# A change to a kernel

A Trainium2 kernel in raw Bass. Each change is traced through the code before it is run; then its result is given, and at the end why.

## The inputs

From the reference program:

~~~python
kernel_name = 'mk_adj_ffn_d1_adj_r2_77c9ef'
~~~

The reference program's inputs, by name, type and shape:

~~~text
x: float32 [10000, 128]
adj: float32 [10000, 10000]
L0_gnn_item_feat: float32 [10000, 128]
L0_gnn_W_item: float32 [128, 128]
L0_gnn_b_item: float32 [128]
L0_gnn_W_user: float32 [128, 128]
L0_gnn_b_user: float32 [128]
L0_ffn_W_gat: float32 [128, 16]
L0_ffn_att_src: float32 [4, 4]
L0_ffn_att_dst: float32 [4, 4]
L0_ffn_b_gat: float32 [16]
L0_ffn_ln_gamma: float32 [16]
L0_ffn_ln_beta: float32 [16]
L0_ffn_W1: float32 [4, 128, 256]
L0_ffn_b1: float32 [4, 256]
L0_ffn_W2: float32 [4, 256, 128]
L0_ffn_b2: float32 [4, 128]
L0_ffn_edge_index: int32 [2, 524288]
~~~

## The kernel

This version passes the check below. Parts that the changes do not touch are left out, as marked.

~~~python
from contextlib import ExitStack
import concourse.bass as bass
from concourse import mybir
ALU = mybir.AluOpType
ACT = mybir.ActivationFunctionType
F32 = mybir.dt.float32
BF16 = mybir.dt.bfloat16
I32 = mybir.dt.int32
AX_X = mybir.AxisListType.X
P = 128
SRC_BITS = 14
LO_BITS = 7
# ... lines 13 to 57 left out
def adj_ffn_kernel(nc, x, adj, item_feat, W_item, b_item, W_user, b_user, W_gat, att_src, att_dst, b_gat,
                   ln_gamma, ln_beta, W1, b1, W2, b2, edge_index, out):
    N, D = x.shape
    NI = item_feat.shape[0]
    E = edge_index.shape[1]
    HEADS, EXP = att_src.shape
# ... lines 64 to 66 left out
    BATCH = 512
    NB = -(-N // BATCH)
# ... lines 69 to 73 left out
    RES = NI - KT * P
# ... lines 75 to 79 left out
    CHUNKS = LOADS
    assert sum(CHUNKS) == KT
    COFF = [sum(CHUNKS[:c]) for c in range(len(CHUNKS))]
    NCH = len(CHUNKS)
    PER = NCH // NLD
# ... lines 85 to 87 left out
    assert NLD % NRAW == 0 and NCH % NT == 0
    EC = E // P
    HC = EC // 2
    VH = 736
    VC = 2 * VH
    UC = 480
    NBLK = NB * BATCH // P
    TPB = 6
    CAP = TPB * P
    HG = 8
    PARTS = 3
    TRI = 3
    NTRI = BATCH // P * TPB // TRI
    ROWS_AS = NTRI * PARTS * HEADS
    TINY = float(2.0 ** -126)
    OUT_OF_LIST = 131072
# ... lines 104 to 109 stand in the diff
    SHARE = 4096
    MOST = 2000
    ROUND = float(3 * 2 ** 22)
    assert NBLK % 2 == 0 and MOST + UC < SHARE and MOST > CAP
    assert VC % (2 * HG) == 0 and HIST_N % 2 == 0 and HIST_LAST > 0
    lists = nc.dram_tensor("edge_lists", [NBLK * CAP, 1], I32).ap()
    lanes_dram = nc.dram_tensor("edge_lanes", [NBLK, CAP], BF16).ap()
    with ExitStack() as ctx:
        def sb(name, shape, dt=F32):
            return ctx.enter_context(nc.sbuf_tensor(name, shape, dt))
        def pb(name, shape, dt=F32):
            return ctx.enter_context(nc.psum_tensor(name, shape, dt))
# ... lines 122 to 128 stand in the diff
        onesb = sb("onesb", [PARTS, P], BF16)
        clamp_count = sb("clamp_count", [P, NBLK])
        left_count = sb("left_count", [P, 1], I32)
        source = sb("source", [P, NBLK * TPB], I32)
        pass_one = ctx.enter_context(ExitStack())
        def hsb(name, shape, dt=F32):
            return pass_one.enter_context(nc.sbuf_tensor(name, shape, dt))
# ... lines 136 to 143 left out
        def psb(name, shape, dt=F32):
            return prep.enter_context(nc.sbuf_tensor(name, shape, dt))
        def psem(name):
            return prep.enter_context(nc.semaphore(name))
        edge_x = psb("edge_x", [P, HC], I32)
        edge_y = psb("edge_y", [P, HC], I32)
        bufA = psb("bufA", [P, HC], I32)
        bufB = psb("bufB", [P, HC], I32)
        bufC = psb("bufC", [P, HC], I32)
        valid = psb("valid", [P, VC], I32)
        codeB = psb("codeB", [P, VC], I32)
# ... lines 155 to 163 stand in the diff
        base = psb("base", [P, NBLK])
        both = psb("both", [P, PAIRS])
        hist_ps = prep.enter_context(nc.psum_tensor("hist_ps", [P, NBLK], F32))
        base_ps = prep.enter_context(nc.psum_tensor("base_ps", [P, NBLK], F32))
        s_ld = psem("edges_loaded")
        s_free = psem("edge_buffers_free")
        s_ldy = psem("second_destinations_loaded")
        s_ldx = psem("second_sources_loaded")
# ... lines 172 to 177 stand in the diff
        s_base = psem("bases_ready")
        s_left = psem("leftover_ready")
        s_leftp = psem("leftover_summed")
        s_slot = psem("slots_ready")
        e_halves = edge_index.rearrange("a (p h c) -> a h p c", p=P, h=2)
        def prep_steps(dve, v):
            n = [0]
            def step(ins, width=0):
                n[0] += 1
                ins.then_inc(s_prep, 1)
                yield 0.1 + width / 960.0
                dve.wait_ge(s_prep, n[0])
            def compact(key, shift, length, spare, marks):
                for bit in compact_stages(length):
                    m = length - bit
                    yield from step(v.tensor_scalar(marks, shift, bit, None, ALU.bitwise_and), length / 2)
                    yield from step(v.scalar_tensor_tensor(out=spare, in0=marks, scalar=0.0, in1=shift,
                                                           op0=ALU.is_equal, op1=ALU.mult), length)
                    yield from step(v.copy_predicated(spare[:, 0:m], marks[:, bit:length], shift[:, bit:length]), m)
                    yield from step(v.copy_predicated(key[:, 0:m], marks[:, bit:length], key[:, bit:length]), m)
                    spare, shift = shift, spare
            invalid, holes = bufA[:, :].bitcast(F32), bufB[:, :].bitcast(F32)
            for h, (code, src) in enumerate(((edge_x, edge_y), (edge_y, edge_x))):
# ... lines 201 to 206 left out
                yield from step(v.scalar_tensor_tensor(out=bufC[:, :], in0=invalid, scalar=0.0, in1=holes,
                                                       op0=ALU.is_equal, op1=ALU.mult), HC)
# ... lines 209 to 222 left out
            dst_i, work, live_i, clamped_i, loose_i = (t[:, 0:VC] for t in (bufA, bufB, bufC, edge_x, edge_y))
# ... lines 224 to 227 left out
            yield from step(v.tensor_scalar(work, valid[:, :], (1 << SRC_BITS) - 1, None, ALU.bitwise_and), VC / 2)
            yield from step(v.scalar_tensor_tensor(out=clamped, in0=work, scalar=float(N - 1), in1=live,
                                                   op0=ALU.is_ge, op1=ALU.mult), VC)
            yield from step(v.scalar_tensor_tensor(out=loose, in0=work, scalar=float(N - 1), in1=live,
                                                   op0=ALU.is_lt, op1=ALU.mult), VC)
# ... lines 233 to 243 stand in the diff
            yield from step(v.tensor_scalar(fixed, loose, 0.0, None, ALU.is_equal), VC / 2)
            yield from step(v.tensor_tensor_scan(holes2, fixed, fixed, 0.0, ALU.add, ALU.max), VC)
            yield from step(v.tensor_tensor(shift2, loose, holes2, ALU.mult), VC)
            yield from step(v.tensor_scalar(nval[:, 2:3], holes2[:, VC - 1:VC], -1.0, float(VC), ALU.mult, ALU.add))
            yield from step(v.tensor_copy(codeB[:, :], valid[:, :]), VC / 2)
            yield from compact(codeB[:, :], shift2, VC, dst_i, marks2)
# ... lines 250 to 317 left out
        with setup:
            def ssb(name, shape, dt=F32):
                return setup.enter_context(nc.sbuf_tensor(name, shape, dt))
            def sem(name):
                return setup.enter_context(nc.semaphore(name))
# ... lines 323 to 328 left out
            att = ssb("att", [P, 2, HE])
            att_w = ssb("att_w", [P, 2, HE])
            tr_ps = [setup.enter_context(nc.psum_tensor(f"items_tr{k}", [P, 4, P], F32)) for k in range(2)]
            h_ps = [setup.enter_context(nc.psum_tensor(f"items_h{k}", [P, 4, P], F32)) for k in range(2)]
            empties = ssb("empties", [P, NBLK * TPB], I32)
            s_pool = sem("pool_step")
            s_dve = sem("vector_step")
            s_empty = sem("lists_emptied")
            s_w = sem("weights_loaded")
            s_items = sem("items_loaded")
            s_wt = sem("weights_transposed")
            s_wtc = sem("weights_copied")
            s_itr = sem("items_transposed")
            s_itc = sem("items_copied")
            s_hmm = sem("items_projected")
# ... lines 344 to 348 left out
            def _(sp):
# ... lines 350 to 354 left out
                sp.dma_start(bias_user[:, :], b_user.unsqueeze(1)).then_inc(s_w, 16)
                sp.dma_start(w_rows[:, 0:HE], W_gat).then_inc(s_w, 16)
                for k, a in enumerate((att_src, att_dst)):
# ... lines 358 to 367 left out
            def _(pool):
                nc.gpsimd.iota(empties[:, :], [[0, NBLK * TPB]], base=EMPTY, channel_multiplier=0).then_inc(s_pool, 1)
                nc.gpsimd.iota(iota_col[:, :], [[1, VH]], base=0, channel_multiplier=0,
                               allow_small_or_imprecise_dtypes=True).then_inc(s_pool, 1)
                nc.gpsimd.iota(iota_blk[:, :], [[1, NBLK]], base=P, channel_multiplier=0,
# ... lines 373 to 379 stand in the diff
                nc.gpsimd.memset(ones[:, :], 1.0).then_inc(s_pool, 1)
                nc.gpsimd.memset(ident[:, :], 0.0).then_inc(s_pool, 1)
                nc.gpsimd.memset(identb[:, :], 0.0).then_inc(s_pool, 1)
                pool.wait_ge(s_pool, 9)
                for m, v in ((ident, 1.0), (identb, 1.0)):
                    nc.gpsimd.affine_select(out=m[:, :], in_=m[:, :], compare_op=ALU.not_equal, fill=v, base=0,
# ... lines 386 to 392 stand in the diff
                for k in range(PARTS):
                    pool.wait_ge(s_pool, 14 + k)
                    nc.gpsimd.affine_select(out=part_sel[:, :, :, :], in_=part_sel[:, :, :, :],
                                            compare_op=ALU.not_equal, fill=1.0, base=-HEADS * k,
                                            pattern=[[-PARTS * HEADS, NTRI], [-1, HEADS], [0, P]],
                                            channel_multiplier=1).then_inc(s_pool, 1)
# ... lines 399 to 401 left out
                for n, quad in enumerate(QUADS):
# ... lines 403 to 405 left out
                    else:
                        w = len(quad)
                        nc.gpsimd.tensor_tensor(h_items[:, quad[0]:quad[0] + w, :], h_items[:, quad[0]:quad[0] + w, :],
                                                bias_item[:, :].unsqueeze(1).broadcast_to([P, w, D]), ALU.add)
            @block.tensor
            def _(pe):
# ... lines 412 to 417 left out
                def turn(n):
                    if n >= 2:
                        pe.wait_ge(s_itc, n - 1)
                    if QUADS[n] == "rest":
                        mm = nc.tensor.transpose(tr_ps[n % 2][:, 0, 0:RES], items_rest[:, :], ident[0:RES, 0:RES])
                    else:
                        for k, b in enumerate(QUADS[n]):
                            mm = nc.tensor.transpose(tr_ps[n % 2][:, k, :], items[:, b, :], ident[:, :])
                    mm.then_inc(s_itr, 1)
                turn(0)
                for n, quad in enumerate(QUADS):
# ... lines 429 to 434 left out
                    for k in range(1 if quad == "rest" else len(quad)):
                        mm = nc.tensor.matmul(h_ps[n % 2][0:m, k, :], items_t[:, n % 2, k, 0:m], w_itemT[:, :],
                                              start=(k == 0), stop=True, skip_group_check=True)
                    mm.then_inc(s_hmm, 1)
# ... lines 439 to 465 left out
            def _(dve):
                n = [0]
                v = nc.vector
                def link(ins):
                    n[0] += 1
                    ins.then_inc(s_dve, 1)
# ... lines 472 to 482 left out
        with one:
            def osb(name, shape, dt=F32):
                return one.enter_context(nc.sbuf_tensor(name, shape, dt))
            def sem(name):
                return one.enter_context(nc.semaphore(name))
# ... lines 488 to 510 left out
            r_ps = one.enter_context(nc.psum_tensor("r_ps", [P, 4, P], F32))
            y_ps = one.enter_context(nc.psum_tensor("y_ps", [P, 4, P], F32))
            row_ps = one.enter_context(nc.psum_tensor("row_ps", [P, 4, ROW], F32))
# ... lines 514 to 545 left out
            def wait(eng, s, value):
                if not isinstance(value, int) or value > 0:
                    eng.wait_ge(s, value)
            def wait_alone(eng, s, value):
                wait(eng, s, value)
                if not isinstance(value, int):
                    eng.nop().then_inc(s_past, 1)
            def batches(eng, body, tail=None):
                for i in range(3):
                    body(i, i % 2)
                with eng.Fori(0, (NB - 4) // 2) as k:
                    body(k * 2 + 3, 1)
                    body(k * 2 + 4, 0)
                body(NB - 1, 1)
                if tail is not None:
                    tail(NB, 0)
# ... lines 562 to 574 left out
            def load_span(eng, i, c, quads):
                nb = LOADS[c]
                wait_alone(eng, s_turn, turned_before(i, c))
                for q in quads:
                    c0 = QW * q + 32 * LOFF[c]
                    load_rows(eng, i, raw[32 * q:32 * q + 32, c % NRAW, 0:GR * 32 * nb].rearrange(
                        "p (g w) -> p g w", g=GR), slice(c0, c0 + 32 * nb), s_raw[c % NRAW])
# ... lines 582 to 599 left out
            def _(sp):
                def body(i, par):
                    last = isinstance(i, int) and i == NB - 1
                    n_rows = LAST_ROWS if last else BATCH
                    u0 = i * BATCH
                    def rows_of(t, n, i):
                        at = i * BATCH
                        return t[at:at + n, :] if isinstance(at, int) else t[bass.ds(at, n), :]
                    if isinstance(i, int) and i == 0:
                        sp.wait_ge(s_zero, 1)
                    wait_alone(sp, s_x1, i - 1)
                    whole_x, over_x = divmod(n_rows, P)
                    sp.dma_start(xt[:, par, 0:whole_x, :],
                                 rows_of(x, whole_x * P, i).rearrange("(t p) f -> p t f", p=P)).then_inc(s_x[par], 16)
                    if over_x:
                        sp.dma_start(xt[0:over_x, par, whole_x, :], x[u0 + whole_x * P:u0 + n_rows, :]
                                     ).then_inc(s_x[par], 16)
                    wait_alone(sp, s_turnr, i)
                    load_rows(sp, i, raw_rest[:, :, 0:RES], slice(KT * P, NI), s_rawr)
                    for c in range(NLD):
                        load_span(sp, i, c, (0, 1))
                batches(sp, body)
            @block.tensor
            def _(pe):
# ... lines 624 to 631 stand in the diff
                    pe.wait_ge(s_relu, i)
                    wait(pe, s_x1, i - 1)
                    for k in range(4):
                        mm = nc.tensor.transpose(r_ps[:, k, :], rT[:, k * P:(k + 1) * P], ident[:, :])
                    mm.then_inc(s_rt, 1)
                def turn_y(i):
                    pe.wait_ge(s_y, i)
                    wait(pe, s_ytc, i - 1)
                    for k in range(4):
                        mm = nc.tensor.transpose(y_ps[:, k, :], y[:, k, :], ident[:, :])
                    mm.then_inc(s_yt, 1)
                def project(i):
                    pe.wait_ge(s_ytc, i)
                    wait(pe, s_rowc, i - 1)
                    for k in range(4):
                        mm = nc.tensor.matmul(row_ps[:, k, :], yT[:, k * P:(k + 1) * P], w_rows[:, :],
                                              start=(k == 0), stop=True, skip_group_check=True)
                    mm.then_inc(s_row, 1)
                def body(i, par, hist=None):
                    first = isinstance(i, int) and i == 0
                    cols = LAST_COLS if isinstance(i, int) and i == NB - 1 else BATCH
                    wait(pe, s_relu, i - 1)
                    pe.wait_ge(s_turnr, i + 1)
                    nc.tensor.matmul(acc[par][:, 0:cols], h_rest[:, :], turned_rest[0:RES, 0:cols // 32, :], start=True, stop=False,
                                     skip_group_check=True).then_inc(s_mmr, 1)
                    for c, nb in enumerate(CHUNKS):
                        pe.wait_ge(s_turn, i * NCH + c + 1)
                        t = turned[:, c % NT, 0:GR * 32 * nb].rearrange("p (g b r) -> p g b r", g=GR, b=nb)
                        for b in range(nb):
                            mm = nc.tensor.matmul(acc[par][:, 0:cols], h_items[:, COFF[c] + b, :], t[:, 0:cols // 32, b, :],
                                                  start=False, stop=False, skip_group_check=True)
                        mm.then_inc(s_mm, 1)
                        if hist is not None:
                            histogram(*hist, c)
                        if c == 2 and not first:
                            turn_r(i)
                        if c == 5:
                            pe.wait_ge(s_u, i + 1)
                            wait(pe, s_utc, i)
                            for k in range(4):
                                mm = nc.tensor.transpose(u_ps[:, k, :], u[:, k, :], ident[:, :])
                            mm.then_inc(s_ut, 1)
                        if c == 10 and not first:
                            turn_y(i)
                        if c == 12 and not first:
                            project(i)
                    pe.wait_ge(s_utc, i + 1)
                    nc.tensor.matmul(acc[par][:, 0:cols], w_userT[:, :], uT[:, 0:cols], start=False, stop=True,
                                     skip_group_check=True).then_inc(s_wu, 1)
                def tail(i, par):
                    turn_r(i)
                    turn_y(i)
                    project(i)
                for i in range(3):
                    body(i, i % 2)
                with pe.Fori(0, (BASE_AFTER - 2) // 2) as k:
                    body(k * 2 + 3, 1)
                    body(k * 2 + 4, 0)
                pe.wait_ge(s_tot, 1)
                nc.tensor.matmul(base_ps[:, :], tri[:, :], tot[:, :], start=True, stop=True).then_inc(s_base, 1)
                with pe.Fori(0, (HIST_FROM - 1 - BASE_AFTER) // 2) as k:
# ... lines 693 to 704 stand in the diff
            @block.scalar
            def _(act):
                def relu(i, par):
                    act.wait_ge(s_wu, i)
                    wait(act, s_rt, i - 1)
                    nc.scalar.activation(rT[:, :], acc[par][:, :], ACT.Relu, bias=bias_user[:, 0:1]).then_inc(s_relu, 1)
                def root(which, value):
                    act.wait_ge(s_var, value)
                    nc.scalar.activation(dev[:, which, :], meanvar[:, which, :, 1], ACT.Sqrt).then_inc(s_dev, 1)
                def normalize(dst, src, which, value):
                    act.wait_ge(s_inv, value)
                    for k in range(4):
                        ins = nc.scalar.activation(dst[:, k, :], src[:, k, :], ACT.Identity,
                                                   bias=shift[:, which, k:k + 1], scale=rdev[:, which, k:k + 1])
                    return ins
                def turn_out(i):
# ... lines 721 to 725 left out
                    act.dma_start(yT_dram[i - 1] if isinstance(i, int) else
# ... lines 727 to 729 left out
                    wait(act, s_rowst[par], half(i - 1, par) * 16)
                    nc.scalar.activation(rows[:, par, :, :], row_ps[:, :, :], ACT.Copy).then_inc(s_rowc, 1)
                    act.wait_ge(s_rowc, i)
                    act.dma_start(dram_rows(table, i), rows[:, par, :, :]).then_inc(s_rowst[par], 16)
                def dram_rows(t, i):
# ... lines 735 to 775 stand in the diff
                    act.wait_ge(s_x1, i)
                    act.dma_start(dram_rows(x1_dram, i), x1[:, 1, :, :]).then_inc(s_x1st[1], 16)
                    turn_out(i)
                    rows_out(i, 1)
                    for k in range(2):
# ... lines 781 to 787 stand in the diff
                at = [0, 0]
                def link(ins):
                    at[1] += 1
                    ins.then_inc(s_dve, 1)
                    dve.wait_ge(s_dve, at[0] + at[1])
                def spread(src, which):
                    for k in range(4):
                        ins = v.bn_stats(stats[:, which, k, :], src[:, k, :])
                    at[1] += 1
                    ins.then_inc(s_dve, 1)
                    wait_alone(dve, s_dve, at[0] + at[1])
                    for k in range(4):
                        ins = v.bn_aggr(meanvar[:, which, k, :], stats[:, which, k, :])
                    link(ins)
                    v.tensor_scalar(meanvar[:, which, :, 1], meanvar[:, which, :, 1], LN_EPS, None,
                                    ALU.add).then_inc(s_var, 1)
                def invert(which, value):
                    dve.wait_ge(s_dev, value)
# ... lines 806 to 808 left out
                def x1_stats(i, par):
                    dve.wait_ge(s_rt, i)
                    wait(dve, s_x1st[par], half(i - 1, par) * 16)
                    ins = v.tensor_tensor(x1[:, par, :, :], r_ps[:, :, :], xt[:, par, :, :], ALU.add)
                    ins.then_inc(s_x1, 1)
                    dve.wait_ge(s_x1, i)
                    spread(x1[:, par, :, :], 1)
                def onehots(g0, n, c):
                    for idx in range(c * n // NCH, (c + 1) * n // NCH):
# ... lines 818 to 825 stand in the diff
                going = [True]
                def prepare(i):
                    if going[0] or i > BASE_AFTER:
                        going[0] = run_prep(prep_chain, RANK_US if i > BASE_AFTER else PREP_US)
                def body(i, par, hist=None):
                    first = isinstance(i, int) and i == 0
                    at[0], at[1] = (0, 0) if first else ((i - 1) * 6 + 3, 0)
                    last = isinstance(i, int) and i == NB - 1
# ... lines 834 to 840 left out
                    for c, nb in enumerate(CHUNKS):
                        n = (LAST_COLS if last else BATCH) * nb
                        wait(dve, s_mm, i * NCH + c - NT + 1)
# ... lines 844 to 864 left out
                def tail(i, par):
                    at[0], at[1] = (NB - 1) * 6 + 3, 0
                    x1_stats(i, 1)
                    invert(1, i * 2)
                    dve.wait_ge(s_lists, 32)
                    v.tensor_scalar(source[:, :], source[:, :], (1 << SRC_BITS) - 1, None, ALU.bitwise_and)
                    link(v.tensor_scalar(list_rows, list_rows, SRC_BITS, None, ALU.logical_shift_right))
# ... lines 872 to 877 stand in the diff
                for i in range(HIST_FROM):
                    body(i, i % 2)
                    if i == BASE_AFTER and going[0]:
                        going[0] = run_prep(prep_chain, 1e9)
                run_prep(prep_chain, 1e9)
                with dve.Fori(0, (NB - 1 - HIST_FROM) // 2) as k:
                    body(k * 2 + HIST_FROM, 1, (k * (2 * HIST_N), HIST_N))
                    body(k * 2 + HIST_FROM + 1, 0, (k * (2 * HIST_N) + HIST_N, HIST_N))
                body(NB - 1, 1, ((NB - 1 - HIST_FROM) * HIST_N, HIST_LAST))
                tail(NB, 0)
# ... lines 888 to 891 left out
        HALVES = FF // P
# ... lines 893 to 898 left out
        NX = 4
# ... lines 900 to 902 left out
        NHB = 3
# ... lines 904 to 908 left out
        with two:
            def tsb(name, shape, dt=F32):
                return two.enter_context(nc.sbuf_tensor(name, shape, dt))
            def sem(name):
                return two.enter_context(nc.semaphore(name))
# ... lines 914 to 968 left out
            turn_ps = two.enter_context(nc.psum_tensor("turned_ps", [P, TP8 * P], BF16))
            hid_ps = two.enter_context(nc.psum_tensor("hid", [P, BATCH], F32))
            out_ps = two.enter_context(nc.psum_tensor("experts", [P, EXP, D], F32))
# ... lines 972 to 1019 left out
            def _(sp):
# ... lines 1021 to 1048 left out
                sp.dma_start(b2_row[:, :], b2.rearrange("e f -> (e f)").unsqueeze(0)).then_inc(s_b2r, 16)
# ... lines 1050 to 1060 left out
                for k in range(NX):
                    over = 16 if k == (NB - 1) % NX and LAST_ROWS % P else 0
                    sp.wait_ge(s_outst[k], (NB - k + NX - 1) // NX * 16 + over)
# ... lines 1064 to 1075 left out
            def _(pe):
                def turn_as(i):
# ... lines 1078 to 1080 left out
                    for k in range(TRI):
                        mm = nc.tensor.transpose(turn_ps[0:ROWS_AS, k * P:(k + 1) * P],
                                                 as_cut[:, k, :, :, :].rearrange("p u a h -> p (u a h)"), identb[:, :])
                    mm.then_inc(s_tp, 1)
                def turn_hot(i, k):
# ... lines 1086 to 1090 left out
                    for t in range(TP8):
                        mm = nc.tensor.transpose(turn_ps[:, t * P:(t + 1) * P], hotT[:, i % 2, k * TP8 + t, :],
                                                 identb[:, :])
                    mm.then_inc(s_ht, 1)
# ... lines 1095 to 1102 left out
                def spread_am(i):
# ... lines 1104 to 1106 left out
                    for t in range(UT):
                        for a in range(PARTS):
                            mm = nc.tensor.matmul(am_ps[:, t, :], hotT[:, i % 2, t, :], am_cut[:, t // TPB, a, :],
                                                  start=(t == 0 and a == 0), stop=(a == PARTS - 1),
                                                  skip_group_check=True)
                    mm.then_inc(s_ame, 1)
                def gather_sum(i):
                    pe.wait_ge(s_cut, (i + 1) * PARTS)
                    pe.wait_ge(s_htc, (i + 1) * NTP)
                    for t in range(UT):
                        mm = nc.tensor.matmul(agg_ps[:, t // TPB, :, :], hot[:, i % 2, t, :], pay_cut[:, t, :, :],
                                              start=(t == 0), stop=(t % TPB == TPB - 1), skip_group_check=True)
                    mm.then_inc(s_agg, 1)
# ... lines 1120 to 1128 left out
                def layer2(i, b, experts):
# ... lines 1130 to 1137 left out
                    for e in experts:
                        for k in range(HALVES):
                            mm = nc.tensor.matmul(out_ps[:, e, :], hidden[:, i % NHB, e * HALVES + k, b * P:(b + 1) * P],
                                                  w2_sb[:, e, k, :], start=False, stop=(k == HALVES - 1),
                                                  skip_group_check=True)
                    if experts[-1] == EXP - 1:
                        mm.then_inc(s_ex, 1)
                def body(i):
# ... lines 1146 to 1216 left out
            def _(act):
# ... lines 1218 to 1246 left out
                def mask(i, k):
# ... lines 1248 to 1251 left out
                    nc.scalar.activation(maskT[:, i % 2, k * TP8:(k + 1) * TP8, :], hotT[:, i % 2, k * TP8:(k + 1) * TP8, :],
                                         ACT.Copy, bias=-BIG, scale=BIG).then_inc(s_mask, 1)
                def gelu(i, f):
# ... lines 1255 to 1258 left out
                    nc.scalar.activation(hidden[:, i % NHB, f, 0:cols_of(i)], hid_ps[:, 0:cols_of(i)], ACT.Gelu,
                                         bias=b1_sb[:, e, k:k + 1]).then_inc(s_gelu, 1)
                def body(i):
                    now, ahead, behind = i < NB, i + 1 < NB, 1 <= i <= NB
                    group = (i - LAG) // PAIR if i >= LAG and (i - LAG) % PAIR == 0 else None
                    def activate(f):
                        if behind:
                            gelu(i - 1, f)
                    def copied(k):
                        if now:
                            copy_hot(i, k)
                    def masked(k):
                        if ahead:
                            mask(i + 1, k)
                    def parted(k):
                        if behind:
                            cut(i - 1, k)
                    if group is not None:
                        deviation(group)
                    if behind:
                        weights(i - 1)
                    if group is not None:
                        gates(group)
                    activate(0)
                    copied(0)
                    activate(1)
                    copied(1)
                    activate(2)
                    copied(2)
                    parted(0)
                    activate(3)
                    parted(1)
                    parted(2)
                    activate(4)
                    masked(0)
                    activate(5)
                    masked(1)
                    if ahead:
                        copy_turned(i + 1)
                    activate(6)
                    activate(7)
                    masked(2)
# ... lines 1301 to 1311 left out
            def _(dve):
                v = nc.vector
                steps = [0]
                def link(ins):
                    steps[0] += 1
                    ins.then_inc(s_dve, 1)
# ... lines 1318 to 1331 left out
                def hots(i):
                    dve.wait_ge(s_bc[i % 2], (i // 2 + 1) * 16)
                    v.tensor_scalar(hotT[:, i % 2, :, :].rearrange("q t p -> q (t p)"), lane_bc[:, i % 2, :],
                                    lane_col[:, 0:1], None, ALU.is_equal).then_inc(s_hotT, 1)
# ... lines 1336 to 1341 left out
                def payload(i):
# ... lines 1343 to 1347 left out
                    v.tensor_tensor(pay_e[:, :, 0:HE].rearrange("p t (h k) -> p t h k", h=HEADS),
                                    gath[:, i % NG, :, 0:HE].rearrange("p t (h k) -> p t h k", h=HEADS),
                                    wt.unsqueeze(3).broadcast_to([P, UT, HEADS, EXP]), ALU.mult).then_inc(s_paye, 1)
# ... lines 1351 to 1433 left out
                def combine(i, b):
# ... lines 1435 to 1437 left out
                    for e in range(EXP):
                        ins = v.scalar_tensor_tensor(out=x1u[:, i % NX, b, :], in0=out_ps[:, e, :],
# ... lines 1440 to 1443 left out
                        else:
                            ins.then_inc(s_comb, 1)
# ... lines 1446 to 1472 left out
                def body(i):
# ... lines 1474 to 1527 left out
        with every:
# ... lines 1529 to 1532 left out
            def sem(name):
                return every.enter_context(nc.semaphore(name))
# ... lines 1535 to 1596 left out
            def wait_alone(eng, s, value):
                eng.wait_ge(s, value)
# ... lines 1599 to 1607 left out
            def _(sp):
                left = sp.value_load(left_count[0:1, 0:1], min_val=0, max_val=E)
                with sp.If(left > 0):
# ... lines 1611 to 1618 left out
                    sp.dma_start(gb2[:, :], b2.rearrange("e f -> (e f)").unsqueeze(0)).then_inc(s_gin, 16)
                    for t, a in ((gbg, b_gat), (ggamma, ln_gamma), (gbeta, ln_beta)):
                        sp.dma_start(t[:, :], a.partition_broadcast(P)).then_inc(s_gin, 16)
                    def body(b, n):
                        sp.wait_ge(s_gfree, b + 1)
                        yb = yT_dram[b // 4] if isinstance(b, int) else yT_dram[bass.ds(b // 4, 1)].rearrange(
                            "a p c -> p (a c)")
                        at = (b % 4) * P
                        yb = yb[:, at:at + P] if isinstance(b, int) else yb[:, bass.ds(at, P)]
                        sp.dma_start(gy[:, :], yb).then_inc(s_gyx, 16)
                        sp.dma_start(gx1[0:n, :], lanes_of(x1_dram, b, n)).then_inc(s_gyx, 16)
# ... lines 1630 to 1642 left out
            def _(pe):
                left = pe.value_load(left_count[0:1, 0:1], min_val=0, max_val=E)
                with pe.If(left > 0):
                    with pe.Fori(0, ALL_COLS) as k:
# ... lines 1647 to 1650 left out
                        with pe.Fori(0, NBLK) as b:
                            n = k * NBLK + b + 1
                            pe.wait_ge(s_gwz, n)
                            for h in range(HEADS):
                                mm = nc.tensor.transpose(wzT_ps[:, h, :], wz[:, h, 0:P], ident[:, :])
                            mm.then_inc(s_gwt, 1)
                            pe.wait_ge(s_gwc, n)
                            for h in range(HEADS):
                                mm = nc.tensor.matmul(num_ps[:, h * EXP:(h + 1) * EXP], wzT[:, h, :],
                                                      edge_rows[:, h * EXP:(h + 1) * EXP], start=(h == 0), stop=True,
                                                      skip_group_check=True)
                            mm.then_inc(s_gnum, 1)
                    pe.wait_ge(s_gin, 16 * G_LOADS)
                    def body(b, n):
                        pe.wait_ge(s_gyx, (b + 1) * 32)
                        for f in range(EXP * HALF_FF):
                            e, k = divmod(f, HALF_FF)
                            mm = nc.tensor.matmul(ghid_ps[f // 4][:, f % 4, :], gw1[:, e, k * P:(k + 1) * P], gy[:, :],
                                                  start=(f % 4 == 0), stop=True, skip_group_check=True)
                        mm.then_inc(s_ghm, 1)
                        pe.wait_ge(s_gha, b + 1)
                        nc.tensor.matmul(gout_ps[:, :, :], ones[0:1, :], gb2[:, :], start=True, stop=False,
                                         skip_group_check=True)
                        for e in range(EXP):
                            for k in range(HALF_FF):
                                mm = nc.tensor.matmul(gout_ps[:, e, :], ghid[:, e * HALF_FF + k, :], gw2[:, e, k, :],
                                                      start=False, stop=(k == HALF_FF - 1), skip_group_check=True)
                        mm.then_inc(s_gex, 1)
                    each_block(pe, body)
            @block.scalar
            def _(act):
                left = act.value_load(left_count[0:1, 0:1], min_val=0, max_val=E)
                with act.If(left > 0):
# ... lines 1684 to 1691 left out
                    def body(b, n):
                        act.wait_ge(s_ghm, b + 1)
                        for f in range(EXP * HALF_FF):
                            e, k = divmod(f, HALF_FF)
                            ins = nc.scalar.activation(ghid[:, f, :], ghid_ps[f // 4][:, f % 4, :], ACT.Gelu,
                                                       bias=gb1[:, e, k:k + 1])
                        ins.then_inc(s_gha, 1)
                        act.wait_ge(s_gsq, b + 1)
                        nc.scalar.activation(gcol[:, 3, :], gcol[:, 2, :], ACT.Sqrt).then_inc(s_gsd, 1)
                        act.wait_ge(s_gge, b + 1)
                        nc.scalar.activation(gexps[:, :, :], gcmp[:, :, :], ACT.Exp).then_inc(s_ggd, 1)
                        act.wait_ge(s_gcols, b + 1)
                        act.dma_start(lanes_of(out, b, n), gx1[0:n, :]).then_inc(s_gout, 16)
# ... lines 1705 to 1707 left out
            def _(dve):
                v = nc.vector
                at = [0, 0]
                def link(ins):
                    at[1] += 1
                    ins.then_inc(s_dve, 1)
                    dve.wait_ge(s_dve, at[0] + at[1])
                left = dve.value_load(left_count[0:1, 0:1], min_val=0, max_val=E)
                with dve.If(left > 0):
# ... lines 1717 to 1773 left out
                    def body(b, n):
                        at[0], at[1] = b * G_TAIL_LINKS + AFTER, 0
                        sums = run_sum[:, b:b + 1, :] if isinstance(b, int) else run_sum[:, bass.ds(b, 1), :]
                        link(v.tensor_scalar(gexps[:, :, :], sums[:, :, HE:ND], 1e-16, None, ALU.add))
                        link(v.reciprocal(gexps[:, :, :], gexps[:, :, :]))
                        h4 = "p b (h k) -> p b h k"
                        link(v.tensor_tensor(gagg[:, :, :].rearrange(h4, h=HEADS), sums[:, :, 0:HE].rearrange(h4, h=HEADS),
                                             gexps[:, :, :].unsqueeze(3).broadcast_to([P, 1, HEADS, EXP]), ALU.mult))
                        center(v, link, gagg[:, :, :], gbg, gsq, gcol, 1).then_inc(s_gsq, 1)
                        dve.wait_ge(s_gsd, b + 1)
                        rank_scores(v, link, gagg[:, :, :], ggamma, gbeta, gcol, gscore, gorder, gcmp, 1
                                    ).then_inc(s_gge, 1)
                        dve.wait_ge(s_ggd, b + 1)
                        link(share_gates(v, link, gorder, gexps, gcol, ggate[:, :, :], 1))
                        dve.wait_ge(s_gyx, (b + 1) * 32)
                        dve.wait_ge(s_gex, b + 1)
                        for e in range(EXP):
                            ins = v.scalar_tensor_tensor(out=gx1[:, :], in0=gout_ps[:, e, :], scalar=ggate[:, 0, e:e + 1],
                                                         in1=gx1[:, :], op0=ALU.mult, op1=ALU.add)
                            if e < EXP - 1:
                                link(ins)
                            else:
                                ins.then_inc(s_gcols, 1)
                        dve.wait_ge(s_gout, (b + 1) * 16)
                        v.nop().then_inc(s_gfree, 1)
# ... lines 1799 to 1818 left out
~~~

## The check

Each version is built for the chip and then run in the instruction-level simulator with its race detector on. The run must end, and the outputs must be finite and agree with the reference within bounds. A version can fail by a data race, a semaphore race, a deadlock, NaN or inf, wrong values, a read of memory that it has not written, or a refusal by the build. The simulator fills memory that was never written with NaN and refuses most reads of bytes that still belong to an earlier tile.

## Change 1, to the kernel above

~~~diff
--- before.py
+++ after.py
@@ -104,6 +104,8 @@
     EMPTY = 200 << SRC_BITS
     HIST_FROM = 13
     HIST_N = 26
+    NSIDE = 3
+    SIDE_LAG = 2
     HIST_LAST = VC // HG - (NB - 1 - HIST_FROM) * HIST_N
     BASE_AFTER = 8
     PAIRS = NBLK // 2
@@ -122,7 +124,7 @@
         ident = sb("ident", [P, P])
         identb = sb("identb", [P, P], BF16)
         ones = sb("ones", [P, P])
-        iota_lane = sb("iota_lane", [P, P, HG], BF16)
+        iota_lane = sb("iota_lane", [P, P], BF16)
         lane_col = sb("lane_col", [P, 1])
         iota_blk = sb("iota_blk", [P, NBLK])
         part_sel = sb("part_sel", [ROWS_AS, NTRI, HEADS, P], BF16)
@@ -155,9 +157,11 @@
         iota_col = psb("iota_col", [P, VH])
         iota_tail = psb("iota_tail", [P, NBLK, HG], BF16)
         tri = psb("tri", [P, P])
-        hot_lane = psb("hot_lane", [P, 2, P, HG], BF16)
+        side_lane = psb("side_lane", [P, NSIDE, HG, P], BF16)
+        step_lane = psb("step_lane", [P, P])
+        sided = psb("sided", [P, NBLK])
         hot_blk = psb("hot_blk", [P, 2, NBLK, HG], BF16)
-        lane_bf = psb("lane_bf", [P, VC], BF16)
+        lane_edge = psb("lane_edge", [P, VC])
         blk_bf = psb("blk_bf", [P, VC], BF16)
         nval = psb("nval", [P, 5])
         tot = psb("tot", [P, NBLK])
@@ -172,6 +176,9 @@
         s_const = psem("constants_ready")
         s_prep = psem("prep_step")
         s_hot = psem("onehots_ready")
+        s_side = psem("lane_sides_ready")
+        s_cum = psem("cumulated_counts_ready")
+        s_clamp = psem("clamped_counts_ready")
         s_hist = psem("onehots_used")
         s_z = psem("histogram_cleared")
         s_tot = psem("totals_ready")
@@ -233,11 +240,11 @@
             yield from step(v.tensor_scalar(dst_i, valid[:, :], SRC_BITS, None, ALU.logical_shift_right), VC / 2)
             yield from step(v.tensor_scalar(dst_i, dst_i, float(N), None, ALU.min), VC / 2)
             yield from step(v.tensor_scalar(work, dst_i, P - 1, None, ALU.bitwise_and), VC / 2)
-            yield from step(v.tensor_copy(lane_bf[:, :], work), VC / 2)
+            yield from step(v.tensor_scalar(lane_edge[:, :], work, -1.0, 0.5, ALU.mult, ALU.add), VC / 2)
             yield from step(v.tensor_scalar(work, dst_i, LO_BITS, None, ALU.logical_shift_right), VC / 2)
             yield from step(v.scalar_tensor_tensor(out=blk_bf[:, :], in0=clamped, scalar=float(P), in1=work,
                                                    op0=ALU.mult, op1=ALU.add), VC)
-            yield from step(v.memset(hot_lane[:, 0, :, 0], 0.0))
+            yield from step(v.memset(side_lane[:, 0, 0, :], 0.0))
             yield from step(v.memset(hot_blk[:, 0, :, 0], 0.0))
             v.nop().then_inc(s_z, 1)
             fixed, holes2, shift2, marks2 = dst_i.bitcast(F32), work.bitcast(F32), live_i, clamped_i
@@ -373,7 +380,7 @@
                                allow_small_or_imprecise_dtypes=True).then_inc(s_pool, 1)
                 nc.gpsimd.iota(iota_tail[:, :, :], [[1, NBLK], [0, HG]], base=P, channel_multiplier=0,
                                allow_small_or_imprecise_dtypes=True).then_inc(s_pool, 1)
-                nc.gpsimd.iota(iota_lane[:, :, :], [[1, P], [0, HG]], base=0, channel_multiplier=0,
+                nc.gpsimd.iota(iota_lane[:, :], [[1, P]], base=0, channel_multiplier=0,
                                allow_small_or_imprecise_dtypes=True).then_inc(s_pool, 1)
                 nc.gpsimd.iota(lane_col[:, :], [[0, 1]], base=0, channel_multiplier=1,
                                allow_small_or_imprecise_dtypes=True).then_inc(s_pool, 1)
@@ -386,7 +393,17 @@
                                             pattern=[[-1, P]], channel_multiplier=1).then_inc(s_pool, 1)
                 nc.gpsimd.affine_select(out=tri[:, :], in_=ones[:, :], compare_op=ALU.is_gt, fill=0.0, base=0,
                                         pattern=[[1, P]], channel_multiplier=-1).then_inc(s_pool, 1)
-                pool.wait_ge(s_pool, 12)
+                nc.gpsimd.memset(step_lane[:, :], 0.0).then_inc(s_pool, 1)
+                pool.wait_ge(s_pool, 13)
+                nc.gpsimd.affine_select(out=step_lane[:, :], in_=step_lane[:, :], compare_op=ALU.not_equal, fill=0.5,
+                                        base=0, pattern=[[-1, P]], channel_multiplier=1).then_inc(s_pool, 1)
+                pool.wait_ge(s_pool, 14)
+                nc.gpsimd.affine_select(out=step_lane[:, :], in_=step_lane[:, :], compare_op=ALU.not_equal, fill=-0.5,
+                                        base=1, pattern=[[-1, P]], channel_multiplier=1).then_inc(s_pool, 1)
+                pool.wait_ge(s_pool, 15)
+                nc.gpsimd.affine_select(out=step_lane[:, :], in_=step_lane[:, :], compare_op=ALU.not_equal, fill=0.5,
+                                        base=-(P - 1), pattern=[[-P, P]], channel_multiplier=1).then_inc(s_pool, 1)
+                pool.wait_ge(s_pool, 16)
                 pool.nop().then_inc(s_const, 1)
                 nc.gpsimd.memset(onesb[:, :], 1.0).then_inc(s_pool, 1)
                 nc.gpsimd.memset(part_sel[:, :, :, :], 0.0).then_inc(s_pool, 1)
@@ -624,8 +641,10 @@
                 def histogram(g0, n, c):
                     for idx in range(c * n // NCH, (c + 1) * n // NCH):
                         pe.wait_ge(s_hot, g0 + idx + 1)
+                        pe.wait_ge(s_side, g0 + idx + 1)
                         for j in range(HG):
-                            mm = nc.tensor.matmul(hist_ps[:, :], hot_lane[:, idx % 2, :, j], hot_blk[:, idx % 2, :, j],
+                            mm = nc.tensor.matmul(hist_ps[:, :], side_lane[:, (g0 + idx) % NSIDE, j, :],
+                                                  hot_blk[:, idx % 2, :, j],
                                                   start=False, stop=False, skip_group_check=True)
                         mm.then_inc(s_hist, 1)
                 def turn_r(i):
@@ -693,12 +712,12 @@
                     body(k * 2 + BASE_AFTER + 1, 1)
                     body(k * 2 + BASE_AFTER + 2, 0)
                 pe.wait_ge(s_z, 1)
-                nc.tensor.matmul(hist_ps[:, :], hot_lane[:, 0, :, 0], hot_blk[:, 0, :, 0], start=True, stop=False,
+                nc.tensor.matmul(hist_ps[:, :], side_lane[:, 0, 0, :], hot_blk[:, 0, :, 0], start=True, stop=False,
                                  skip_group_check=True).then_inc(s_hist, 2)
-                with pe.Fori(0, (NB - 1 - HIST_FROM) // 2) as k:
-                    body(k * 2 + HIST_FROM, 1, (k * (2 * HIST_N), HIST_N))
-                    body(k * 2 + HIST_FROM + 1, 0, (k * (2 * HIST_N) + HIST_N, HIST_N))
-                body(NB - 1, 1, ((NB - 1 - HIST_FROM) * HIST_N, HIST_LAST))
+                for i in range(HIST_FROM, NB):
+                    body(i, i % 2, ((i - HIST_FROM) * HIST_N, HIST_N if i < NB - 1 else HIST_LAST))
+                pe.wait_ge(s_cum, 1)
+                nc.tensor.matmul(hist_ps[:, :], step_lane[:, :], sided[:, :], start=True, stop=True).then_inc(s_clamp, 1)
                 pe.wait_ge(s_left, 1)
                 nc.tensor.matmul(base_ps[:, 0:1], ones[:, :], nval[:, 4:5], start=True, stop=True).then_inc(s_leftp, 1)
                 tail(NB, 0)
@@ -735,41 +754,58 @@
                     at = (i - 1) * BATCH
                     r = t[at:at + BATCH, :] if isinstance(at, int) else t[bass.ds(at, BATCH), :]
                     return r.rearrange("(t p) f -> p t f", p=P)
+                def sides(i, c):
+                    if c < 0:
+                        i, c = i - 1, c + NCH
+                    if not isinstance(i, int) or i < HIST_FROM:
+                        return
+                    g0, n = (i - HIST_FROM) * HIST_N, HIST_N if i < NB - 1 else HIST_LAST
+                    for g in range(g0 + c * n // NCH, g0 + (c + 1) * n // NCH):
+                        act.wait_ge(s_hist, max(g - NSIDE, -1) + 3)
+                        for j in range(HG):
+                            ins = nc.scalar.activation(side_lane[:, g % NSIDE, j, :], iota_lane[:, :], ACT.Sign,
+                                                       bias=lane_edge[:, g * HG + j:g * HG + j + 1])
+                        ins.then_inc(s_side, 1)
+                def load(i, c):
+                    load_span(act, i, c, (2, 3))
+                    sides(i, c - SIDE_LAG)
                 def body(i, par):
                     first = isinstance(i, int) and i == 0
                     if first:
                         act.wait_ge(s_zero, 1)
                     for c in range(0, 5):
-                        load_span(act, i, c, (2, 3))
+                        load(i, c)
                     if not first:
                         relu(i, 1 - par)
                     root(0, 1 if first else i * 2)
-                    load_span(act, i, 5, (2, 3))
+                    load(i, 5)
                     normalize(u, xt[:, par, :, :], 0, 1 if first else i * 2).then_inc(s_u, 1)
                     for c in range(6, 9):
-                        load_span(act, i, c, (2, 3))
+                        load(i, c)
                     act.wait_ge(s_ut, i + 1)
                     wait(act, s_wu, i)
                     nc.scalar.activation(uT[:, :], u_ps[:, :, :], ACT.Copy).then_inc(s_utc, 1)
                     for c in range(9, 11):
-                        load_span(act, i, c, (2, 3))
+                        load(i, c)
                     if not first:
                         root(1, i * 2 + 1)
                     for c in range(11, 13):
-                        load_span(act, i, c, (2, 3))
+                        load(i, c)
                     if not first:
                         normalize(y, x1[:, 1 - par, :, :], 1, i * 2 + 1).then_inc(s_y, 1)
                         act.wait_ge(s_x1, i)
                         act.dma_start(dram_rows(x1_dram, i), x1[:, 1 - par, :, :]).then_inc(s_x1st[1 - par], 16)
                     for c in range(13, 15):
-                        load_span(act, i, c, (2, 3))
+                        load(i, c)
                     if not first:
                         turn_out(i)
                     for c in range(15, 18):
-                        load_span(act, i, c, (2, 3))
+                        load(i, c)
                     if not first:
                         rows_out(i, 1 - par)
                 def tail(i, par):
+                    for c in range(SIDE_LAG):
+                        sides(i, c - SIDE_LAG)
                     relu(i, 1)
                     root(1, i * 2)
                     normalize(y, x1[:, 1, :, :], 1, i * 2).then_inc(s_y, 1)
@@ -781,7 +817,15 @@
                         act.wait_ge(s_x1st[k], NB // 2 * 16)
                         act.wait_ge(s_rowst[k], NB // 2 * 16)
                     act.wait_ge(s_ytst, NB * 16)
-                batches(act, body, tail)
+                for i in range(3):
+                    body(i, i % 2)
+                with act.Fori(0, (HIST_FROM - 3) // 2) as k:
+                    body(k * 2 + 3, 1)
+                    body(k * 2 + 4, 0)
+                act.wait_ge(s_z, 1)
+                for i in range(HIST_FROM, NB):
+                    body(i, i % 2)
+                tail(NB, 0)
             @block.vector
             def _(dve):
                 v = nc.vector
@@ -818,8 +862,6 @@
                         dve.wait_ge(s_hist, g0 + idx + 1 if not isinstance(g0 + idx, int) or g0 + idx else 2)
                         at_g = (g0 + idx) * HG
                         key = slice(at_g, at_g + HG) if isinstance(at_g, int) else bass.ds(at_g, HG)
-                        v.tensor_tensor(hot_lane[:, idx % 2, :, :], lane_bf[:, key].unsqueeze(1).broadcast_to([P, P, HG]),
-                                        iota_lane[:, :, :], ALU.is_equal)
                         v.tensor_tensor(hot_blk[:, idx % 2, :, :],
                                         blk_bf[:, key].unsqueeze(1).broadcast_to([P, NBLK, HG]),
                                         iota_tail[:, :, :], ALU.is_equal).then_inc(s_hot, 1)
@@ -872,6 +914,8 @@
                     v.tensor_copy(lane_rows.rearrange("b (t p) -> b t p", p=P),
                                   list_rows.rearrange("b (p t) -> b t p", p=P)).then_inc(s_rows2, 1)
                     dve.wait_ge(s_hist, 2 + VC // HG)
+                    v.tensor_copy(sided[:, :], hist_ps[:, :]).then_inc(s_cum, 1)
+                    dve.wait_ge(s_clamp, 1)
                     v.tensor_copy(clamp_count[:, :], hist_ps[:, :])
                     dve.wait_ge(s_leftp, 1)
                     v.tensor_copy(left_count[:, :], base_ps[:, 0:1])
~~~

### Trace

1. The diff, hunk by hunk.
 - Constants: `NSIDE = 3` and `SIDE_LAG = 2` are added.
 - `iota_lane` becomes `[P, P]` BF16.
 - `hot_lane` goes. `side_lane` (3 slots of `[HG, P]`), `step_lane`, `sided` and `lane_edge` (F32 `[P, VC]`, replacing `lane_bf`) come in.
 - Semaphores `s_side`, `s_cum` and `s_clamp` are added.
 - Prep chain: `lane_edge` = 0.5 - lane; the memset moves to `side_lane[:, 0, 0, :]`.
 - Pool: a one-row iota, a memset and three selects that build `step_lane`; the `s_pool` wait before `s_const` goes from 12 to 16.
 - PE `histogram`: also waits on `s_side` and reads `side_lane`.
 - PE main stream: the last bodies are unrolled, then a wait on `s_cum` and a `step_lane` matmul into `hist_ps` that increments `s_clamp`.
 - Scalar: `sides` and `load` are added, `batches` is opened out, and a wait on `s_z` is placed before body 13.
 - Vector: the lane one-hot is removed from `onehots`; the tail copies `hist_ps` to `sided`, increments `s_cum`, waits `s_clamp`, then copies `clamp_count`.

2. Arithmetic of the new histogram. Sign(p - lane + 0.5) is +1 for p >= lane and -1 for p < lane, never 0. So `hist_ps[p, b]` = S(p) = 2C(p) - T, with C the cumulative count and T the total. The wanted count is 0.5*(S(p) - S(p-1)), and for p = 0 it is 0.5*(S(0) + S(127)), since S(127) = T. Does `step_lane` hold this? The first select fills 0.5 where p = i. The second, base 1, fills -0.5 where i = p + 1. The third, base -127 and pattern -128, fills 0.5 only at p = 127, i = 0. The matmul contracts over the partition of `step_lane`, so the output is right. Values 0..127 and ±1 are exact in BF16. The arithmetic closes.

3. Pool counts. Does the wait for 13 cover the `step_lane` memset? Before it, the passing code counted 12 increments: 9, two ident selects, then `tri`. The memset makes 13, and the selects make 14, 15 and 16, each waited for before the next. The later loop prints `pool.wait_ge(s_pool, 14 + k)` as a threshold on the memset of `part_sel`, which is now the 18th increment (`onesb` 17, `part_sel` 18). Does k = 0 then fail to wait for the memset? The old count was 12, then 13 and 14, so 14 was exact. Now 14 is already met before `part_sel` is cleared. The first select reads and rewrites `part_sel` in place directly after the memset, also on Pool. The two later selects wait for 15 and 16, also already met. The line is unchanged.

4. Does that matter? Core k of Pool serves its own 16 partitions for each instruction, and the Trainium skill's page on the GPSIMD engine says staleness arises when an instruction reads partitions that another core wrote in the preceding one. Here each select reads the same partitions it writes, so values would most likely hold. A detector that wants a semaphore between same-engine instructions could still report it, since the passing code waits at exactly this spot. This is a possible race, left open for the ranking.

5. Slot reuse in `side_lane`. For g = 0, 1, 2 the Scalar wait is max(g-3, -1) + 3 = 2, met by the zero matmul's `then_inc(s_hist, 2)`, which has read slot 0. For g = 3 the wait is 3: group 0 is done. For g = 100 the wait is 100 = 2 + 98, so groups 0..97 are done and slot 100 % 3 = 1 was last read by group 97. PE waits `s_side` for g + 1 before reading. `lane_edge` is complete before `s_z`, because each `step` waits on `s_prep` before the nop, and Scalar waits for `s_z`. This closes.

6. Scalar loop split. Bodies 0..2, five trips giving 3..12, then 13 to NB - 1; parity 13 % 2 = 1 follows body 12 with 0. Is every group produced? `sides(i, c - 2)` handles chunks 16 and 17 of body i - 1 at loads 0 and 1 of body i, and the Scalar tail handles the last two before `relu`. With VC // HG = 184 groups in all, `s_side` ends at 184. PE then finishes body NB - 1 with `s_hist` at 186. The relative places of statistics and one-hots inside Vector's body are in lines left out, so no finding rests there.

7. The end of the phase. PE order after body NB - 1 is:
 `pe.wait_ge(s_cum, 1)`, the `step_lane` matmul, `pe.wait_ge(s_left, 1)`, the leftover matmul, `tail(NB, 0)`.
 Who increments `s_cum`? Only Vector's tail: `v.tensor_copy(sided[:, :], hist_ps[:, :]).then_inc(s_cum, 1)`. What precedes it there? The tail begins with `x1_stats(i, 1)` for i = NB, whose first line is `dve.wait_ge(s_rt, i)`.

8. Who raises `s_rt` to NB? `turn_r` does, once per call: `mm.then_inc(s_rt, 1)`. In PE bodies it is called when `c == 2 and not first`, so bodies 1..NB-1 give NB - 1 increments. The NB-th comes from `turn_r(i)` in PE's `tail(NB, 0)`, which stands after `pe.wait_ge(s_cum, 1)` in the PE stream. PE waits for `s_cum`, which is issued after Vector's wait for `s_rt` >= NB; that needs `turn_r(NB)`, which PE issues only after the wait it is stuck at.

9. Could something break the cycle? Scalar's tail reaches `relu(NB)` and increments `s_relu`, but does not increment `s_rt`. Vector cannot pass a semaphore wait in its own stream. In the old code Vector's tail only waited for PE's `s_hist` and `s_leftp`, and PE's `s_left` comes from the prep chain, finished earlier; so PE reached its tail freely. The cycle is new and does not depend on timing.

10. Ranking. The Pool ordering in step 4 is only possible, and each core touches its own partitions. The cycle of steps 7 and 8 is met on every schedule that reaches the end of pass one. The forecast is a deadlock between `s_cum` on PE and `s_rt` on Vector.

Verdict before the run: it deadlocks (chance of passing: 3 in 100).

### Result

The version failed with a data race.

~~~text
RaceCondition: Single-core race (core 0)
READ(part_sel) without proper synchronization with prior op WRITE(part_sel) which is Pool instruction #23, but this READ is only synchronized with Pool instructions through #21.
Prior Instruction I-104 :  PL Memset out=[dt.bfloat16@part_sel_set:[[4096, 96], [1, 4096]]] mode=Const constant=0  update:S[pool_step]++1
Current Instruction I-106 :  PL TensorScalarAffineSelect out=[dt.bfloat16@part_sel_set:[[4096, 96], [1, 4096]]] in=[R[Pool_val_1065353216_107], dt.bfloat16@part_sel_set:[[4096, 96], [1, 4096]]] base=0 pattern=[[-12, 8], [-1, 4], [0, 128]] channel_multiplier=1 compare_op=AluOpType.not_equal fill_value=nan  update:S[pool_step]++1
~~~

## Trying a fix

Step 3 found it: I-104, Pool #23, clears `part_sel`; I-106 is the k = 0 select, covered through #21. A separate counter for `step_lane` restores the numbers 12 and 14 + k. The patch also mends the cycle of steps 7 and 8 by placing PE's `s_cum` wait after its tail.

~~~diff
--- before.py
+++ after.py
@@ -340,4 +340,5 @@
             empties = ssb("empties", [P, NBLK * TPB], I32)
             s_pool = sem("pool_step")
+            s_step = sem("step_lane_step")
             s_dve = sem("vector_step")
             s_empty = sem("lists_emptied")
@@ -394,15 +395,16 @@
                 nc.gpsimd.affine_select(out=tri[:, :], in_=ones[:, :], compare_op=ALU.is_gt, fill=0.0, base=0,
                                         pattern=[[1, P]], channel_multiplier=-1).then_inc(s_pool, 1)
-                nc.gpsimd.memset(step_lane[:, :], 0.0).then_inc(s_pool, 1)
-                pool.wait_ge(s_pool, 13)
+                nc.gpsimd.memset(step_lane[:, :], 0.0).then_inc(s_step, 1)
+                pool.wait_ge(s_step, 1)
                 nc.gpsimd.affine_select(out=step_lane[:, :], in_=step_lane[:, :], compare_op=ALU.not_equal, fill=0.5,
-                                        base=0, pattern=[[-1, P]], channel_multiplier=1).then_inc(s_pool, 1)
-                pool.wait_ge(s_pool, 14)
+                                        base=0, pattern=[[-1, P]], channel_multiplier=1).then_inc(s_step, 1)
+                pool.wait_ge(s_step, 2)
                 nc.gpsimd.affine_select(out=step_lane[:, :], in_=step_lane[:, :], compare_op=ALU.not_equal, fill=-0.5,
-                                        base=1, pattern=[[-1, P]], channel_multiplier=1).then_inc(s_pool, 1)
-                pool.wait_ge(s_pool, 15)
+                                        base=1, pattern=[[-1, P]], channel_multiplier=1).then_inc(s_step, 1)
+                pool.wait_ge(s_step, 3)
                 nc.gpsimd.affine_select(out=step_lane[:, :], in_=step_lane[:, :], compare_op=ALU.not_equal, fill=0.5,
-                                        base=-(P - 1), pattern=[[-P, P]], channel_multiplier=1).then_inc(s_pool, 1)
-                pool.wait_ge(s_pool, 16)
+                                        base=-(P - 1), pattern=[[-P, P]], channel_multiplier=1).then_inc(s_step, 1)
+                pool.wait_ge(s_step, 4)
+                pool.wait_ge(s_pool, 12)
                 pool.nop().then_inc(s_const, 1)
                 nc.gpsimd.memset(onesb[:, :], 1.0).then_inc(s_pool, 1)
@@ -717,9 +719,9 @@
                 for i in range(HIST_FROM, NB):
                     body(i, i % 2, ((i - HIST_FROM) * HIST_N, HIST_N if i < NB - 1 else HIST_LAST))
-                pe.wait_ge(s_cum, 1)
-                nc.tensor.matmul(hist_ps[:, :], step_lane[:, :], sided[:, :], start=True, stop=True).then_inc(s_clamp, 1)
                 pe.wait_ge(s_left, 1)
                 nc.tensor.matmul(base_ps[:, 0:1], ones[:, :], nval[:, 4:5], start=True, stop=True).then_inc(s_leftp, 1)
                 tail(NB, 0)
+                pe.wait_ge(s_cum, 1)
+                nc.tensor.matmul(hist_ps[:, :], step_lane[:, :], sided[:, :], start=True, stop=True).then_inc(s_clamp, 1)
             @block.scalar
             def _(act):
~~~

With `s_pool` back at its old numbers, k = 0 waits for the `part_sel` memset, and any left-out wait on that counter keeps its meaning. `turn_r(NB)` now precedes the `s_cum` wait, so Vector can reach its copy. The risks are one more semaphore, left-out lines in PE's or Scalar's waits, and a stall between the Sign groups and the loads. They look smaller than the two faults mended. Chance of passing: 77 in 100.

The patched version passed the check.

The pass confirms that the `part_sel` race is gone and that pass one ends; the patched version was not run on a chip. The patch cures both faults, with the selects ordered as before the change. It costs one more semaphore, and the `step_lane` matmul now follows PE's tail. The separate counter was not run without the hunk that moves the `s_cum` wait, so the cycle itself was never shown by a run.

## Why change 1 failed

A literal threshold holds only while the increments in front of it keep their number; before the change 12 stood ahead of `onesb`, so 14 + k was exact. The message supplies the deciding rule: Pool program order is not accepted as synchronization. The Trainium skill's GPSIMD page names the stale read only where a different core wrote the partitions, so by that page likely only the checker objects here. For the second fault: an engine's stream cannot pass a wait, so PE has to issue what Vector needs before `s_cum`.

The trace in hindsight. Step 3 found the exact lines and count. Step 4 then set them aside: "This is a possible race, left open for the ranking", and step 10 ranked it below the cycle, on the ground that "each core touches its own partitions". That answers what the chip would do, while the check includes a race detector. The printed code showed the habit that detector demands: each in-place select on `step_lane` waits for the one before. The wait falls short on every schedule, and it lies in the Pool setup, long before the end of pass one.

Steps 7 and 8 describe a second fault that the printed code supports. It was not seen in a run, since the race stopped the failing version first, and the patched version no longer has it. One sentence of step 9 needs correction: in the old code Vector's tail did not wait only for PE's `s_hist` and `s_leftp`, since `x1_stats` already waited there for `s_rt`. The cycle does not rest on that sentence, because old PE reached `tail(NB, 0)` without waiting for anything in Vector's tail that comes after that wait.

To carry over. When a change inserts increments on a counting semaphore, recount every later literal threshold on it. Under this check, treat a read as a race report when its waits can be met without the completion of the write it depends on and no drain or barrier stands between the two, even if both are Pool instructions, and rank it ahead of any hang later in the program.
